# A change to a kernel

A Trainium2 kernel in Tile for eight cores. Each change is traced through the code before it is run; then its result is given, and at the end why.

## The inputs

From the reference program:

~~~python
kernel_name = 'mk_adaln_ffn_d2_seqx_r4_0bfec2'
~~~

The reference program's inputs, by name, type and shape, before any split over the cores:

~~~text
x: bfloat16 [64, 64, 1024]
cond_128: bfloat16 [64, 128]
fside_S_0: bfloat16 [64]
L0_cond_weight: bfloat16 [64, 16, 9]
L0_cond_c_weight: bfloat16 [64, 128]
L0_ffn_base_w: bfloat16 [1024, 1024]
L0_ffn_base_b: bfloat16 [1024]
L0_ffn_A: bfloat16 [64, 1024]
L0_ffn_B: bfloat16 [16, 1024, 64]
L0_ffn_router_w: bfloat16 [16, 1024]
L1_cond_W0: bfloat16 [128, 128]
L1_cond_b0: bfloat16 [128]
L1_cond_W1: bfloat16 [128, 128]
L1_cond_b1: bfloat16 [128]
L1_cond_W2: bfloat16 [128, 8]
L1_cond_b2: bfloat16 [8]
L1_cond_weight: bfloat16 [8, 64, 64, 1]
L1_cond_bias_k: bfloat16 [8, 64]
L1_ffn_base_W: bfloat16 [1024, 1024]
L1_ffn_gate_W: bfloat16 [28, 1024]
L1_ffn_lora_A: bfloat16 [28, 8, 1024]
L1_ffn_lora_B: bfloat16 [28, 1024, 8]
~~~

## The kernel

This version passes the check below.

~~~python
from concourse import bass, mybir
from concourse.libnrt import PhysicalAddress, get_dma_mask_from_physical, logical_to_physical_core_id
BF = mybir.dt.bfloat16
F32 = mybir.dt.float32
ALU = mybir.AluOpType
ACT = mybir.ActivationFunctionType
AX = mybir.AxisListType
CORES = ("core_a", "core_b", "hbm")
def input_shard_spec():
    return {
        "x": (CORES, None, None),
        "cond_128": (CORES, None),
        "L0_ffn_base_w": (CORES, None),
        "L0_ffn_A": (CORES, None),
        "L0_ffn_router_w": (CORES, None),
        "L0_ffn_B": (CORES, None, None),
        "L1_ffn_base_W": (CORES, None),
        "L1_ffn_gate_W": (None, CORES),
        "L1_ffn_lora_A": (None, None, CORES),
        "L1_ffn_lora_B": (None, CORES, None),
    }
def kernel(tc, ins, outs):
    nc = tc.nc
    out = outs[0]
    NT = 4
    with (
        nc.allow_low_precision("bf16 activations"),
        nc.allow_non_contiguous_dma("small strided loads"),
        tc.tile_pool(name="const", bufs=1) as cp,
        tc.tile_pool(name="work", bufs=2) as wp,
        tc.tile_pool(name="acc", bufs=4, space=bass.MemoryType.PSUM) as accp,
        tc.tile_pool(name="tp", bufs=2, space=bass.MemoryType.PSUM) as tpp,
        tc.tile_pool(name="sm", bufs=2, space=bass.MemoryType.PSUM) as smp,
    ):
        def acc():
            return accp.tile([128, 512], F32, tag="acc", name="acc")
        def tpb():
            return tpp.tile([128, 1024], BF, tag="tp", name="tpb")
        def sm():
            return smp.tile([128, 512], F32, tag="sm", name="smp")
        def accb():
            return accp.tile([128, 1024], BF, tag="acc", name="accb")
        def ct(shape, dt, name):
            return cp.tile(shape, dt, name=name, tag=name)
        xp = [ct([128, 1032], BF, f"xp{t}") for t in range(NT)]
        cw = ct([64, 144], BF, "cw")
        cwp = ct([64, 23, 16], BF, "cwp")
        nw = cp.tile([128, 1024], BF, name="nw", tag="n2k", bufs=4)
        nar = cp.tile([10, 1024], BF, name="nar", tag="n2k", bufs=4)
        nB = cp.tile([128, 2, 512], BF, name="nB", tag="n2k", bufs=4)
        nW = cp.tile([128, 1024], BF, name="nW", tag="n2k", bufs=4)
        nla = ct([112, 2, 128], BF, "nla")
        ng_ = ct([28, 128], BF, "ng")
        nlb = ct([28, 1024], BF, "nlb")
        nlT = ct([128, 8, 28], BF, "nlT")
        cnat = ct([8, 128], BF, "cnat")
        ccw = ct([64, 128], BF, "ccw")
        fsb = ct([128, 64], BF, "fsb")
        w0 = ct([128, 128], BF, "w0")
        w1 = ct([128, 128], BF, "w1")
        w2 = ct([128, 8], BF, "w2")
        b0 = ct([128, 1], BF, "b0")
        b1 = ct([128, 1], BF, "b1")
        b2 = ct([8, 8], BF, "b2")
        bk = ct([8, 64], BF, "bk")
        wd = ct([128, 4, 64], BF, "wd")
        wd2 = ct([128, 4, 2, 64], BF, "wd2")
        bbb = ct([128, 1024], BF, "bbb")
        T = ct([128, 2, 8, 64], BF, "T")
        ident = ct([128, 128], BF, "ident")
        i64 = ct([128, 64], BF, "i64")
        m16 = ct([128, 16], BF, "m16")
        mg8 = ct([128, 8], BF, "mg8")
        sel = ct([8, 4, 2, 64], BF, "sel")
        Sx = [ct([128, 8, 130], BF, f"Sx{t}") for t in range(NT)]
        BD = ct([128, 4, 128], BF, "BD")
        dum = ct([1, 8], BF, "dum")
        W1 = ct([128, 8, 1104], BF, "W1")
        W2 = ct([128, 8, 1024], BF, "W2")
        W3 = ct([128, 8, 1532], BF, "W3")
        S1 = ct([128, 1104], BF, "S1")
        S2 = ct([128, 1024], BF, "S2")
        S3 = ct([128, 1532], BF, "S3")
        OG = [ct([128, 7, 1024], BF, f"OG{t}") for t in range(NT)]
        ots = [ct([128, 1024], BF, f"ot{t}") for t in range(NT)]
        st = {}
        E = mybir.EngineType
        with tc.collective(
            replica_groups=[list(range(8))],
            shared_outs=[W1[:], W2[:], W3[:], *[o[:] for o in OG]],
            sems=12,
        ) as cc, tc.manual_schedule(engines={E.PE, E.DVE, E.Activation, E.Pool, E.SP}):
            xf = ins["x"].rearrange("n c l -> (n c) l")
            la = ins["L1_ffn_lora_A"].rearrange("e r d -> (e r) d")
            def ldx(t):
                nc.sync.dma_start(out=xp[t][:, 4:1028], in_=xf[t * 128:(t + 1) * 128, :])
            nc.sync.dma_start(out=cw[:], in_=ins["L0_cond_weight"].rearrange("o c k -> o (c k)"))
            nc.scalar.dma_start(out=nw[:], in_=ins["L0_ffn_base_w"][:, :])
            ldx(0)
            nc.scalar.dma_start(out=nar[0:8, :], in_=ins["L0_ffn_A"][:, :])
            nc.scalar.dma_start(out=nar[8:10, :], in_=ins["L0_ffn_router_w"][:, :])
            ldx(1)
            nc.gpsimd.memset(ident[:], 0.0)
            nc.gpsimd.affine_select(
                out=ident[:], in_=ident[:], compare_op=ALU.not_equal, fill=1.0, base=0,
                pattern=[[-1, 128]], channel_multiplier=1)
            nc.gpsimd.dma_start(out=cnat[:], in_=ins["cond_128"][:, :])
            nc.gpsimd.dma_start(out=ccw[:], in_=ins["L0_cond_c_weight"][:, :])
            nc.gpsimd.dma_start(out=fsb[:], in_=ins["fside_S_0"][:].partition_broadcast(128))
            nc.sync.dma_start(out=w0[:], in_=ins["L1_cond_W0"][:, :])
            nc.sync.dma_start(out=b0[:], in_=ins["L1_cond_b0"][:].unsqueeze(1))
            nc.sync.dma_start(out=w1[:], in_=ins["L1_cond_W1"][:, :])
            nc.sync.dma_start(out=b1[:], in_=ins["L1_cond_b1"][:].unsqueeze(1))
            ldx(2)
            nc.sync.dma_start(
                out=nB[:], in_=ins["L0_ffn_B"].rearrange("e (p i) r -> p e (i r)", i=8))
            ldx(3)
            nc.sync.dma_start(out=w2[:], in_=ins["L1_cond_W2"][:, :])
            nc.sync.dma_start(out=b2[:], in_=ins["L1_cond_b2"][:].partition_broadcast(8))
            nc.sync.dma_start(out=bk[:], in_=ins["L1_cond_bias_k"][:, :])
            nc.sync.dma_start(
                out=wd[:], in_=ins["L1_cond_weight"].rearrange("(h k) o i u -> (k o) h (i u)", k=2))
            nc.sync.dma_start(out=nW[:], in_=ins["L1_ffn_base_W"][:, :])
            nc.sync.dma_start(out=nla[:], in_=la.rearrange("(q p) d -> p q d", q=2))
            nc.sync.dma_start(out=ng_[:], in_=ins["L1_ffn_gate_W"][:, :])
            nc.sync.dma_start(out=nlb[:], in_=ins["L1_ffn_lora_B"].rearrange("e o r -> e (o r)"))
            nc.sync.dma_start(out=bbb[:], in_=ins["L0_ffn_base_b"][:].partition_broadcast(128))
            nc.vector.memset(dum[:], 0.0)
            nc.vector.memset(cwp[:], 0.0)
            for t in range(NT):
                nc.vector.memset(xp[t][:, 0:4], 0.0)
                nc.vector.memset(xp[t][:, 1028:1032], 0.0)
            nc.vector.memset(BD[:], 0.0)
            nc.scalar.activation(out=dum[:], in_=dum[:], func=ACT.Gelu)
            nc.gpsimd.memset(sel[:], 1.0)
            nc.gpsimd.affine_select(
                out=sel[:], in_=sel[:], compare_op=ALU.is_equal, fill=0.0, base=0,
                pattern=[[-2, 4], [-1, 2], [0, 64]], channel_multiplier=1)
            nc.gpsimd.memset(S3[96:128, 1276:1532], 0.0)
            nc.vector.tensor_copy(out=cwp[:, 7:16, :], in_=cw[:].rearrange("o (c k) -> o k c", k=9))
            nc.vector.tensor_tensor(out=i64[:], in0=ident[:, 0:64], in1=ident[:, 64:128], op=ALU.add)
            nc.vector.reduce_sum(out=m16[:], in_=ident[:].rearrange("p (g c) -> p c g", c=16), axis=AX.X)
            nc.vector.reduce_sum(out=mg8[:], in_=ident[:].rearrange("p (g c) -> p g c", c=16), axis=AX.X)
            pT = tpb()
            for u in range(16):
                nc.tensor.transpose(
                    pT[:, u * 64:(u + 1) * 64], cwp[:, u:u + 8, :].rearrange("o u c -> o (u c)"), ident[0:64, 0:64])
            nc.vector.tensor_copy(out=T[:].rearrange("p b u o -> p (b u o)"), in_=pT[:])
            p1 = accb()
            nwv = nw[:].rearrange("o (j p) -> o p j", p=8)
            narv = nar[:].rearrange("o (j p) -> o p j", p=8)
            for p in range(8):
                nc.tensor.transpose(p1[:, p * 128:(p + 1) * 128], nwv[:, 7 - p, :], ident[:])
            p1b = tpb()
            for p in range(8):
                nc.tensor.transpose(p1b[:, p * 10:(p + 1) * 10], narv[:, 7 - p, :], ident[0:10, 0:10])
            S1v = S1[:].rearrange("j (p f) -> j p f", p=8)
            p1v = p1[:].rearrange("j (p f) -> j p f", p=8)
            nc.scalar.copy(out=S1v[:, 0:4, 0:128], in_=p1v[:, 0:4])
            nc.vector.tensor_copy(out=S1v[:, 4:8, 0:128], in_=p1v[:, 4:8])
            nc.vector.tensor_copy(out=S1v[:, :, 128:138], in_=p1b[:, 0:80].rearrange("j (p f) -> j p f", p=8))
            for h in range(2):
                lo, hi = h * 552, (h + 1) * 552
                inc = cc.remote_dma_broadcast_einops(
                    W1[:, :, lo:hi], S1[:, lo:hi], remote_sem=cc.sems[h], repeat="R p f -> S p R f")
                cc.wait_inc(cc.sems[h], inc, acquire=[W1[:, :, lo:hi]])
            def shard2():
                p2 = accb()
                for i in range(8):
                    nc.tensor.transpose(p2[:, i * 128:(i + 1) * 128], nB2[:, i, :], ident[:])
                S2v = S2[:].rearrange("k (o i) -> k i o", i=8)
                p2v = p2[:].rearrange("k (i o) -> k i o", i=8)
                nc.scalar.copy(out=S2v[:, 0:4], in_=p2v[:, 0:4])
                nc.vector.tensor_copy(out=S2v[:, 4:8], in_=p2v[:, 4:8])
                inc = cc.remote_dma_broadcast_einops(W2[:], S2[:], remote_sem=cc.sems[2], repeat="R p f -> S p R f")
                cc.wait_inc(cc.sems[2], inc, acquire=[W2[:]])
            def shard3():
                p3 = accb()
                for c in range(8):
                    nc.tensor.transpose(p3[:, c * 128:(c + 1) * 128], nW[:, c * 128:(c + 1) * 128], ident[:])
                p3b = tpb()
                nlv = nlb[:].rearrange("e (o r) -> e r o", r=8)
                for r in range(8):
                    nc.tensor.transpose(p3b[:, 512 + r * 28:512 + (r + 1) * 28], nlv[:, r, :], ident[0:28, 0:28])
                for q in range(2):
                    nc.tensor.transpose(p3b[:, q * 112:(q + 1) * 112], nla[:, q, :], ident[0:112, 0:112])
                nc.tensor.transpose(p3b[:, 224:252], ng_[:], ident[0:28, 0:28])
                nc.vector.tensor_copy(out=nlT[:], in_=p3b[:, 512:736].rearrange("o (r e) -> o r e", r=8))
                nc.scalar.copy(out=S3[:, 0:512], in_=p3[:, 0:512])
                nc.vector.tensor_copy(out=S3[:, 512:1024], in_=p3[:, 512:1024])
                nc.scalar.copy(out=S3[:, 1024:1276], in_=p3b[:, 0:252])
            def shard3b():
                p3c = tpb()
                for q in range(2):
                    nc.tensor.transpose(
                        p3c[0:112, q * 128:(q + 1) * 128],
                        nlT[:, 4 * q:4 * q + 4, :].rearrange("o r e -> o (r e)"), ident[:])
                nc.vector.tensor_copy(out=S3[0:112, 1276:1532], in_=p3c[0:112, 0:256])
                inc = cc.remote_dma_broadcast_einops(W3[:], S3[:], remote_sem=cc.sems[3], repeat="R p f -> S p R f")
                cc.wait_inc(cc.sems[3], inc, acquire=[W3[:]])
            cT = ct([128, 72], BF, "cT")
            ctxb = ct([128, 8, 64], F32, "ctxb")
            def ctx():
                pc = tpb()
                nc.tensor.transpose(pc[:, 0:8], cnat[:], ident[0:8, 0:8])
                nc.tensor.transpose(pc[:, 8:72], ccw[:], ident[0:64, 0:64])
                nc.vector.tensor_copy(out=cT[:], in_=pc[:, 0:72])
                cTb = cp.tile([128, 8, 128], BF, name="cTb", tag="bb")
                nc.vector.tensor_copy(out=cTb[:], in_=cT[:, 0:8].unsqueeze(2).broadcast_to([128, 8, 128]))
                st["cTb"] = cTb
            def ctx2():
                px, cTb = acc(), st["cTb"]
                for n in range(8):
                    nc.tensor.matmul(px[:, n * 64:(n + 1) * 64], lhsT=cTb[:, n, :], rhs=cT[:, 8:72], start=True, stop=True)
                nc.vector.tensor_tensor(
                    out=ctxb[:], in0=px[:].rearrange("p (n o) -> p n o", n=8),
                    in1=fsb[:].unsqueeze(1).broadcast_to([128, 8, 64]), op=ALU.add)
            def mlp(i):
                w, b = ((w0, b0), (w1, b1))[i]
                h = cT[:, 0:8] if i == 0 else st["h"]
                ph = sm()
                nc.tensor.matmul(ph[:, 0:8], lhsT=w[:], rhs=h, start=True, stop=True)
                hT_ = ct([128, 8], BF, f"hmlp{i}")
                nc.scalar.activation(out=hT_[:], in_=ph[:, 0:8], func=ACT.Gelu, bias=b[:])
                st["h"] = hT_[:]
            def att_l():
                pa = sm()
                nc.tensor.matmul(pa[0:8, 0:8], lhsT=st["h"], rhs=w2[:], start=True, stop=True)
                al = ct([8, 8], F32, "al")
                nc.vector.tensor_tensor(out=al[:], in0=pa[0:8, 0:8], in1=b2[:], op=ALU.add)
                am = ct([8, 1], F32, "am")
                nc.vector.reduce_max(out=am[:], in_=al[:], axis=AX.X)
                nc.vector.tensor_scalar_mul(out=am[:], in0=am[:], scalar1=-1.0)
                ae = ct([8, 8], F32, "ae")
                asum = ct([8, 1], F32, "asum")
                nc.scalar.activation(out=ae[:], in_=al[:], func=ACT.Exp, bias=am[:], accum_out=asum[:])
                st["ae"] = ae, asum
            def att_s():
                ae, asum = st["ae"]
                nc.vector.reciprocal(out=asum[:], in_=asum[:])
                att = ct([8, 8], BF, "att")
                nc.vector.tensor_scalar_mul(out=att[:], in0=ae[:], scalar1=asum[:])
                st["att"] = att
            aggb = ct([128, 8, 64], F32, "aggb")
            attT = ct([8, 8], BF, "attT")
            D = ct([128, 4, 8, 64], BF, "D")
            def att_t():
                pt = tpb()
                nc.tensor.transpose(pt[0:8, 0:8], st["att"][:], ident[0:8, 0:8])
                nc.vector.tensor_copy(out=attT[:], in_=pt[0:8, 0:8])
                attTb = cp.tile([8, 8, 128], BF, name="attTb", tag="bb")
                nc.vector.tensor_copy(out=attTb[:], in_=attT[:].unsqueeze(2).broadcast_to([8, 8, 128]))
                st["attTb"] = attTb
            def att_b():
                ps = sm()
                for c in range(4):
                    nc.tensor.matmul(ps[:, c * 8:(c + 1) * 8], lhsT=sel[:, c, :, :].rearrange("k h o -> k (h o)"),
                                     rhs=attT[:], start=True, stop=True)
                pb = acc()
                for n in range(8):
                    nc.tensor.matmul(pb[:, n * 64:(n + 1) * 64], lhsT=st["attTb"][:, n, :], rhs=bk[:], start=True, stop=True)
                attb = ct([128, 4, 8], BF, "attb")
                nc.vector.tensor_copy(out=attb[:], in_=ps[:, 0:32].rearrange("p (c n) -> p c n", c=4))
                nc.scalar.copy(out=aggb[:], in_=pb[:].rearrange("p (n o) -> p n o", n=8))
                st["attb"] = attb
            def mix_d(c):
                nc.gpsimd.tensor_tensor(
                    out=D[:, c, :, :], in0=i64[:].unsqueeze(1).broadcast_to([128, 8, 64]),
                    in1=st["attb"][:, c, :].unsqueeze(2).broadcast_to([128, 8, 64]), op=ALU.mult)
            def mix_w():
                pg = acc()
                for c in range(4):
                    nc.tensor.matmul(pg[:], lhsT=wd2[:, c, :, :].rearrange("p d i -> p (d i)"),
                                     rhs=D[:, c, :, :].rearrange("p n o -> p (n o)"), start=(c == 0), stop=(c == 3))
                pgv = pg[:].rearrange("p (t n o) -> p t n o", t=4, n=2)
                nc.vector.tensor_copy(out=BD[0:64, :, 0:64], in_=pgv[0:64, :, 0, :])
                nc.scalar.copy(out=BD[64:128, :, 64:128], in_=pgv[64:128, :, 1, :])
            xb = [xp[t][:, 4:1028] for t in range(NT)]
            def bias_x(t):
                nc.gpsimd.tensor_tensor(out=xb[t], in0=xb[t], in1=bbb[:], op=ALU.add)
            hT = [ct([128, 8, 128], BF, f"hT{t}") for t in range(NT)]
            def conv_a(t):
                pq = accb()
                for q in range(8):
                    nc.tensor.transpose(pq[:, q * 128:(q + 1) * 128], xp[t][:, q:q + 1024:8], ident[:])
                xT = wp.tile([128, 8, 8, 16], BF, tag="xT", name="xT")
                pv = pq[:].rearrange("j (q n c) -> j q n c", q=8, n=8)
                xv = xT[:].rearrange("j n q c -> j q n c")
                ed = wp.tile([128, 8, 16], BF, tag="ed", name="ed")
                nc.vector.tensor_tensor(
                    out=ed[:], in0=xp[t][:, 1024:1032].unsqueeze(2).broadcast_to([128, 8, 16]),
                    in1=m16[:].unsqueeze(1).broadcast_to([128, 8, 16]), op=ALU.mult)
                nc.scalar.copy(out=xv[:, :, 0:4], in_=pv[:, :, 0:4])
                nc.vector.tensor_copy(out=xv[:, :, 4:8], in_=pv[:, :, 4:8])
                st["xT", t] = xT
                st["ed", t] = ed
            def conv_b(t):
                xT = st["xT", t]
                pq2 = tpb()
                for n in range(8):
                    nc.tensor.transpose(
                        pq2[:, n * 128:(n + 1) * 128], xT[:, n, :, :].rearrange("j q c -> j (q c)"), ident[:])
                pe = sm()
                nc.tensor.matmul(pe[:, 0:8], lhsT=st["ed", t][:].rearrange("p q c -> p (q c)"), rhs=mg8[:],
                                 start=True, stop=True)
                pv2 = pq2[:].rearrange("p (n j) -> p n j", n=8)
                nc.scalar.copy(out=Sx[t][:, 4:8, 0:128], in_=pv2[:, 4:8, :])
                nc.vector.tensor_copy(out=Sx[t][:, 0:4, 0:128], in_=pv2[:, 0:4, :])
                nc.vector.tensor_copy(out=Sx[t][:, :, 128:129], in_=pe[:, 0:8].unsqueeze(2))
            def conv_mm(t):
                for n in range(2):
                    po = acc()
                    for g in range(4):
                        for b in range(2):
                            nc.tensor.matmul(
                                po[:, g * 128:(g + 1) * 128].rearrange("j (p o) -> j p o", p=8),
                                lhsT=Sx[t][:, 4 * n + g, b:b + 128],
                                rhs=T[:, b, :, 16 * g:16 * g + 16], start=(b == 0), stop=(b == 1))
                    nc.vector.tensor_tensor(
                        out=hT[t][:, :, n * 64:(n + 1) * 64].rearrange("j p (g o) -> j g p o", g=4),
                        in0=po[:].rearrange("j (g p o) -> j g p o", g=4, p=8),
                        in1=ctxb[:, 2 * t + n, :].rearrange("j (g o) -> j g o", g=4).unsqueeze(2)
                        .broadcast_to([128, 4, 8, 16]),
                        op=ALU.add)
            conv_a(0)
            conv_a(1)
            ctx()
            conv_b(0)
            ctx2()
            mlp(0)
            conv_b(1)
            conv_mm(0)
            conv_a(2)
            mlp(1)
            nB2 = cp.tile([128, 8, 128], BF, name="nB2", tag="n2k", bufs=4)
            nc.gpsimd.tensor_copy(out=nB2[:].rearrange("p i (e r) -> p i e r", e=2),
                                  in_=nB[:].rearrange("p e (i r) -> p i e r", i=8))
            nc.gpsimd.tensor_copy(out=wd2[:], in_=wd[:].unsqueeze(2).broadcast_to([128, 4, 2, 64]))
            conv_mm(1)
            att_l()
            conv_b(2)
            shard2()
            conv_a(3)
            att_s()
            conv_mm(2)
            att_t()
            conv_b(3)
            att_b()
            conv_mm(3)
            bias_x(0)
            mix_d(0)
            mix_d(1)
            W1v = W1[:].rearrange("j r (p f) -> j r p f", p=8)
            x1 = [cp.tile([128, 1024], BF, name=f"x1{t}", tag="n2k", bufs=4) for t in range(NT)]
            yT = [ct([128, 8, 128], BF, f"yT{t}") for t in range(3)]
            def topk_gate(lg, n, eps, scale):
                m8 = wp.tile([128, 8], F32, tag="m8", name="m8")
                nc.vector.max(out=m8[:], in_=lg)
                nm = wp.tile([128, 1], F32, tag="nm", name="nm")
                nc.vector.tensor_scalar_mul(out=nm[:], in0=m8[:, 0:1], scalar1=-1.0)
                E = wp.tile([128, n], F32, tag=f"E{n}", name="E")
                Z = wp.tile([128, 1], F32, tag="Z", name="Z")
                Ev = E[:].rearrange("p (a b) -> p a b", b=lg.shape[2]) if len(lg.shape) == 3 else E[:]
                nc.scalar.activation(out=Ev, in_=lg, func=ACT.Exp, bias=nm[:], accum_out=Z[:])
                Em = wp.tile([128, n], F32, tag=f"Em{n}", name="Em")
                s = wp.tile([128, 1], F32, tag="s", name="s")
                Emv = Em[:].rearrange("p (a b) -> p a b", b=lg.shape[2]) if len(lg.shape) == 3 else Em[:]
                nc.vector.scalar_tensor_tensor(
                    out=Emv, in0=lg, scalar=m8[:, 1:2], in1=Ev, op0=ALU.is_ge, op1=ALU.mult, accum_out=s[:])
                if eps:
                    nc.vector.scalar_tensor_tensor(
                        out=s[:], in0=Z[:], scalar=eps, in1=s[:], op0=ALU.mult, op1=ALU.add)
                r = wp.tile([128, 1], F32, tag="r", name="r")
                nc.vector.reciprocal(out=r[:], in_=s[:])
                nc.vector.tensor_scalar_mul(out=r[:], in0=r[:], scalar1=scale)
                return Em, r
            def logits0(t):
                ps0 = sm()
                pv = ps0[:, 0:80].rearrange("p (r f) -> p r f", r=8)
                for p in range(8):
                    nc.tensor.matmul(pv, lhsT=hT[t][:, p, :], rhs=W1v[:, :, p, 128:138],
                                     start=(p == 0), stop=(p == 7))
                Em, r = topk_gate(pv[:, :, 8:10], 16, 1e-6, 0.5)
                hs = wp.tile([128, 64], BF, tag="hs", name="hs")
                nc.vector.tensor_scalar_mul(
                    out=hs[:].rearrange("p (a b) -> p a b", a=8), in0=pv[:, :, 0:8], scalar1=r[:])
                P = wp.tile([128, 16, 64], BF, tag="P", name="P")
                nc.vector.tensor_tensor(
                    out=P[:], in0=hs[:].unsqueeze(1).broadcast_to([128, 16, 64]),
                    in1=Em[:].unsqueeze(2).broadcast_to([128, 16, 64]), op=ALU.mult)
                st["P", t] = P
            def base0(t, h, ps):
                if (t, h) not in st:
                    st[t, h] = acc()
                av = st[t, h][:].rearrange("p (r f) -> p r f", r=4)
                for p in ps:
                    nc.tensor.matmul(av, lhsT=hT[t][:, p, :], rhs=W1v[:, 4 * h:4 * h + 4, p, 0:128],
                                     start=(p == 0), stop=False)
            def tr_p(t):
                P = st["P", t]
                pp = tpb()
                for c in range(8):
                    nc.tensor.transpose(pp[:, c * 128:(c + 1) * 128],
                                        P[:, 2 * c:2 * c + 2, :].rearrange("p e r -> p (e r)"), ident[:])
                PT = wp.tile([128, 8, 128], BF, tag="PT", name="PT")
                ppv = pp[:].rearrange("p (c m) -> p c m", c=8)
                nc.scalar.copy(out=PT[:, 4:8, :], in_=ppv[:, 4:8, :])
                nc.vector.tensor_copy(out=PT[:, 0:4, :], in_=ppv[:, 0:4, :])
                st["PT", t] = PT
            def delta0(t, h):
                PT, a = st["PT", t], st[t, h]
                for c in range(8):
                    nc.tensor.matmul(a[:], lhsT=PT[:, c, :], rhs=W2[:, c, h * 512:(h + 1) * 512],
                                     start=False, stop=(c == 7))
                nc.vector.tensor_tensor(out=x1[t][:, h * 512:(h + 1) * 512], in0=a[:],
                                        in1=xb[t][:, h * 512:(h + 1) * 512], op=ALU.add)
            def cond1(t):
                y = yT[t % 3]
                for h in range(2):
                    py = acc()
                    for c in range(4):
                        d = 4 * h + c
                        nc.tensor.matmul(py[:, c * 128:(c + 1) * 128], lhsT=x1[t][:, d * 128:(d + 1) * 128],
                                         rhs=BD[:, t, :], start=True, stop=True)
                    nc.vector.tensor_tensor(
                        out=y[:, 4 * h:4 * h + 4, :], in0=py[:].rearrange("p (c m) -> p c m", c=4),
                        in1=aggb[:, 2 * t:2 * t + 2, :].rearrange("p n o -> p (n o)").unsqueeze(1)
                        .broadcast_to([128, 4, 128]), op=ALU.add)
            def logits1(t):
                y = yT[t % 3]
                ps1 = sm()
                for c in range(8):
                    nc.tensor.matmul(ps1[:, 0:252], lhsT=y[:, c, :], rhs=W3[:, c, 1024:1276],
                                     start=(c == 0), stop=(c == 7))
                Em, r = topk_gate(ps1[:, 224:252], 28, 0.0, 2.0)
                G = wp.tile([128, 28], F32, tag="G", name="G")
                nc.vector.tensor_scalar_mul(out=G[:], in0=Em[:], scalar1=r[:])
                H = wp.tile([128, 8, 28], BF, tag="H", name="H")
                nc.vector.tensor_tensor(
                    out=H[:], in0=ps1[:, 0:224].rearrange("p (e r) -> p r e", e=28),
                    in1=G[:].unsqueeze(1).broadcast_to([128, 8, 28]), op=ALU.mult)
                st["H", t] = H
            def base1(t, i, w):
                n = w // 128
                a = acc()
                st["o", t, i] = a
                y = yT[t % 3]
                av = a[:, 0:w].rearrange("p (r f) -> p r f", r=n)
                for c in range(8):
                    nc.tensor.matmul(av, lhsT=y[:, c, :], rhs=W3[:, n * i:n * i + n, c * 128:(c + 1) * 128],
                                     start=(c == 0), stop=False)
            def tr_h(t):
                H = st["H", t]
                pp = tpb()
                for q in range(2):
                    nc.tensor.transpose(pp[0:112, q * 128:(q + 1) * 128],
                                        H[:, 4 * q:4 * q + 4, :].rearrange("p r e -> p (r e)"), ident[:])
                HT = wp.tile([112, 2, 128], BF, tag="HT", name="HT")
                nc.scalar.copy(out=HT[:], in_=pp[0:112, 0:256].rearrange("p (q m) -> p q m", q=2))
                st["HT", t] = HT
            def lora1(t, i, w):
                n = w // 128
                a, HT = st["o", t, i], st["HT", t]
                av = a[:, 0:w].rearrange("p (r f) -> p r f", r=n)
                for q in range(2):
                    nc.tensor.matmul(
                        av, lhsT=HT[:, q, :], rhs=W3[0:112, n * i:n * i + n, 1276 + q * 128:1276 + (q + 1) * 128],
                        start=False, stop=(q == 1))
                nc.vector.tensor_tensor(out=ots[t][:, w * i:w * i + w], in0=a[:, 0:w],
                                        in1=x1[t][:, w * i:w * i + w], op=ALU.add)
            def out1(t, i, w):
                base1(t, i, w)
                lora1(t, i, w)
            base0(0, 0, range(4))
            base0(0, 1, range(4))
            logits0(0)
            base0(0, 0, range(4, 8))
            base0(0, 1, range(4, 8))
            shard3()
            logits0(1)
            base0(1, 0, range(8))
            shard3b()
            tr_p(0)
            base0(1, 1, range(8))
            for t in (1, 2, 3):
                bias_x(t)
                if t < 3:
                    mix_d(t + 1)
            delta0(0, 0)
            tr_p(1)
            delta0(0, 1)
            logits0(2)
            delta0(1, 0)
            mix_w()
            delta0(1, 1)
            cond1(0)
            base0(2, 0, range(8))
            cond1(1)
            base0(2, 1, range(4))
            tr_p(2)
            base0(2, 1, range(4, 8))
            logits1(0)
            delta0(2, 0)
            delta0(2, 1)
            logits0(3)
            logits1(1)
            base1(0, 0, 512)
            tr_h(0)
            cond1(2)
            lora1(0, 0, 512)
            out1(0, 1, 512)
            base0(3, 0, range(8))
            logits1(2)
            base0(3, 1, range(4))
            tr_p(3)
            tr_h(1)
            base0(3, 1, range(4, 8))
            out1(1, 0, 512)
            out1(1, 1, 512)
            tr_h(2)
            out1(2, 0, 512)
            delta0(3, 0)
            delta0(3, 1)
            cond1(3)
            logits1(3)
            out1(2, 1, 512)
            base1(3, 0, 256)
            base1(3, 1, 256)
            tr_h(3)
            lora1(3, 0, 256)
            lora1(3, 1, 256)
            out1(3, 2, 256)
            out1(3, 3, 256)
            pieces = [(0, 0, 1024), (1, 0, 1024), (2, 0, 512), (2, 512, 512)]
            pieces += [(3, 256 * i, 256) for i in range(4)]
            pieces = [(t, lo, w, cc.sems[4 + k]) for k, (t, lo, w) in enumerate(pieces)]
            ov = out.rearrange("(r t n) c l -> r t (n c) l", r=8, t=NT)
            ovr = out.rearrange("(r t n) c l -> t (n c) r l", r=8, t=NT)
            def phys(arm, rank):
                return logical_to_physical_core_id(arm.logical - arm.logical % 8 + rank, arm.node_id_4)
            for arm in tc.SwitchCoreId([mybir.EngineType.Pool, mybir.EngineType.SP], n=256):
                rank = arm.logical % 8
                root = phys(arm, 0)
                if rank:
                    pa = PhysicalAddress.from_phys(root, node_id=arm.node_id_4)
                    for t, lo, w, sem in pieces:
                        cc.remote_dma(
                            OG[t][:, rank - 1, lo:lo + w], ots[t][:, lo:lo + w], remote_sem=sem,
                            pid=pa.pnc, routing_id=pa.rid,
                            dma_engine_mask=get_dma_mask_from_physical(arm.pa.phys, root))
                else:
                    inc = sum(bin(get_dma_mask_from_physical(phys(arm, r), root)).count("1") for r in range(1, 8))
                    for t, lo, w, sem in pieces:
                        nc.sync.dma_start(out=ov[0, t][:, lo:lo + w], in_=ots[t][:, lo:lo + w])
                        cc.wait_inc(sem, inc, acquire=[OG[t][:, :, lo:lo + w]])
                        nc.sync.dma_start(out=ovr[t][:, 1:8, lo:lo + w], in_=OG[t][:, :, lo:lo + w])
~~~

## The check

Each version is built for the chip and then run in the instruction-level simulator with its race detector on. The run must end, and the outputs must be finite and agree with the reference within bounds. A version can fail by a data race, a semaphore race, a deadlock, NaN or inf, wrong values, a read of memory that it has not written, or a refusal by the build. The simulator fills memory that was never written with NaN and refuses most reads of bytes that still belong to an earlier tile. Tile gives a tile its slot at its first write; tiles of one tag take their slots in the order in which the code first writes them, while other ready work may be reordered; a deadlock over slots is found when the kernel is built.

## Change 1, to the kernel above

~~~diff
--- before.py
+++ after.py
@@ -92,14 +92,14 @@
         ) as cc, tc.manual_schedule(engines={E.PE, E.DVE, E.Activation, E.Pool, E.SP}):
             xf = ins["x"].rearrange("n c l -> (n c) l")
             la = ins["L1_ffn_lora_A"].rearrange("e r d -> (e r) d")
-            def ldx(t):
-                nc.sync.dma_start(out=xp[t][:, 4:1028], in_=xf[t * 128:(t + 1) * 128, :])
-            nc.sync.dma_start(out=cw[:], in_=ins["L0_cond_weight"].rearrange("o c k -> o (c k)"))
-            nc.scalar.dma_start(out=nw[:], in_=ins["L0_ffn_base_w"][:, :])
-            ldx(0)
+            def ldx(eng, t):
+                eng.dma_start(out=xp[t][:, 4:1028], in_=xf[t * 128:(t + 1) * 128, :])
+            nc.sync.dma_start(out=nw[:], in_=ins["L0_ffn_base_w"][:, :])
+            nc.scalar.dma_start(out=cw[:], in_=ins["L0_cond_weight"].rearrange("o c k -> o (c k)"))
+            ldx(nc.sync, 0)
             nc.scalar.dma_start(out=nar[0:8, :], in_=ins["L0_ffn_A"][:, :])
             nc.scalar.dma_start(out=nar[8:10, :], in_=ins["L0_ffn_router_w"][:, :])
-            ldx(1)
+            ldx(nc.sync, 1)
             nc.gpsimd.memset(ident[:], 0.0)
             nc.gpsimd.affine_select(
                 out=ident[:], in_=ident[:], compare_op=ALU.not_equal, fill=1.0, base=0,
@@ -111,20 +111,11 @@
             nc.sync.dma_start(out=b0[:], in_=ins["L1_cond_b0"][:].unsqueeze(1))
             nc.sync.dma_start(out=w1[:], in_=ins["L1_cond_W1"][:, :])
             nc.sync.dma_start(out=b1[:], in_=ins["L1_cond_b1"][:].unsqueeze(1))
-            ldx(2)
-            nc.sync.dma_start(
-                out=nB[:], in_=ins["L0_ffn_B"].rearrange("e (p i) r -> p e (i r)", i=8))
-            ldx(3)
             nc.sync.dma_start(out=w2[:], in_=ins["L1_cond_W2"][:, :])
             nc.sync.dma_start(out=b2[:], in_=ins["L1_cond_b2"][:].partition_broadcast(8))
             nc.sync.dma_start(out=bk[:], in_=ins["L1_cond_bias_k"][:, :])
             nc.sync.dma_start(
                 out=wd[:], in_=ins["L1_cond_weight"].rearrange("(h k) o i u -> (k o) h (i u)", k=2))
-            nc.sync.dma_start(out=nW[:], in_=ins["L1_ffn_base_W"][:, :])
-            nc.sync.dma_start(out=nla[:], in_=la.rearrange("(q p) d -> p q d", q=2))
-            nc.sync.dma_start(out=ng_[:], in_=ins["L1_ffn_gate_W"][:, :])
-            nc.sync.dma_start(out=nlb[:], in_=ins["L1_ffn_lora_B"].rearrange("e o r -> e (o r)"))
-            nc.sync.dma_start(out=bbb[:], in_=ins["L0_ffn_base_b"][:].partition_broadcast(128))
             nc.vector.memset(dum[:], 0.0)
             nc.vector.memset(cwp[:], 0.0)
             for t in range(NT):
@@ -137,15 +128,6 @@
                 out=sel[:], in_=sel[:], compare_op=ALU.is_equal, fill=0.0, base=0,
                 pattern=[[-2, 4], [-1, 2], [0, 64]], channel_multiplier=1)
             nc.gpsimd.memset(S3[96:128, 1276:1532], 0.0)
-            nc.vector.tensor_copy(out=cwp[:, 7:16, :], in_=cw[:].rearrange("o (c k) -> o k c", k=9))
-            nc.vector.tensor_tensor(out=i64[:], in0=ident[:, 0:64], in1=ident[:, 64:128], op=ALU.add)
-            nc.vector.reduce_sum(out=m16[:], in_=ident[:].rearrange("p (g c) -> p c g", c=16), axis=AX.X)
-            nc.vector.reduce_sum(out=mg8[:], in_=ident[:].rearrange("p (g c) -> p g c", c=16), axis=AX.X)
-            pT = tpb()
-            for u in range(16):
-                nc.tensor.transpose(
-                    pT[:, u * 64:(u + 1) * 64], cwp[:, u:u + 8, :].rearrange("o u c -> o (u c)"), ident[0:64, 0:64])
-            nc.vector.tensor_copy(out=T[:].rearrange("p b u o -> p (b u o)"), in_=pT[:])
             p1 = accb()
             nwv = nw[:].rearrange("o (j p) -> o p j", p=8)
             narv = nar[:].rearrange("o (j p) -> o p j", p=8)
@@ -164,14 +146,33 @@
                 inc = cc.remote_dma_broadcast_einops(
                     W1[:, :, lo:hi], S1[:, lo:hi], remote_sem=cc.sems[h], repeat="R p f -> S p R f")
                 cc.wait_inc(cc.sems[h], inc, acquire=[W1[:, :, lo:hi]])
+                if h == 0:
+                    ldx(nc.gpsimd, 2)
+            nc.gpsimd.dma_start(
+                out=nB[:], in_=ins["L0_ffn_B"].rearrange("e (p i) r -> p e (i r)", i=8))
+            ldx(nc.gpsimd, 3)
+            nc.gpsimd.dma_start(out=nW[:], in_=ins["L1_ffn_base_W"][:, :])
+            nc.gpsimd.dma_start(out=nla[:], in_=la.rearrange("(q p) d -> p q d", q=2))
+            nc.gpsimd.dma_start(out=ng_[:], in_=ins["L1_ffn_gate_W"][:, :])
+            nc.gpsimd.dma_start(out=nlb[:], in_=ins["L1_ffn_lora_B"].rearrange("e o r -> e (o r)"))
+            nc.gpsimd.dma_start(out=bbb[:], in_=ins["L0_ffn_base_b"][:].partition_broadcast(128))
+            nc.vector.tensor_copy(out=cwp[:, 7:16, :], in_=cw[:].rearrange("o (c k) -> o k c", k=9))
+            nc.vector.tensor_tensor(out=i64[:], in0=ident[:, 0:64], in1=ident[:, 64:128], op=ALU.add)
+            nc.vector.reduce_sum(out=m16[:], in_=ident[:].rearrange("p (g c) -> p c g", c=16), axis=AX.X)
+            nc.vector.reduce_sum(out=mg8[:], in_=ident[:].rearrange("p (g c) -> p g c", c=16), axis=AX.X)
+            pT = tpb()
+            for u in range(16):
+                nc.tensor.transpose(
+                    pT[:, u * 64:(u + 1) * 64], cwp[:, u:u + 8, :].rearrange("o u c -> o (u c)"), ident[0:64, 0:64])
+            nc.vector.tensor_copy(out=T[:].rearrange("p b u o -> p (b u o)"), in_=pT[:])
             def shard2():
                 p2 = accb()
                 for i in range(8):
                     nc.tensor.transpose(p2[:, i * 128:(i + 1) * 128], nB2[:, i, :], ident[:])
                 S2v = S2[:].rearrange("k (o i) -> k i o", i=8)
                 p2v = p2[:].rearrange("k (i o) -> k i o", i=8)
-                nc.scalar.copy(out=S2v[:, 0:4], in_=p2v[:, 0:4])
-                nc.vector.tensor_copy(out=S2v[:, 4:8], in_=p2v[:, 4:8])
+                nc.scalar.mul(out=S2v[:, 0:4], in_=p2v[:, 0:4], mul=0.5)
+                nc.vector.tensor_scalar_mul(out=S2v[:, 4:8], in0=p2v[:, 4:8], scalar1=0.5)
                 inc = cc.remote_dma_broadcast_einops(W2[:], S2[:], remote_sem=cc.sems[2], repeat="R p f -> S p R f")
                 cc.wait_inc(cc.sems[2], inc, acquire=[W2[:]])
             def shard3():
@@ -195,7 +196,7 @@
                     nc.tensor.transpose(
                         p3c[0:112, q * 128:(q + 1) * 128],
                         nlT[:, 4 * q:4 * q + 4, :].rearrange("o r e -> o (r e)"), ident[:])
-                nc.vector.tensor_copy(out=S3[0:112, 1276:1532], in_=p3c[0:112, 0:256])
+                nc.vector.tensor_scalar_mul(out=S3[0:112, 1276:1532], in0=p3c[0:112, 0:256], scalar1=2.0)
                 inc = cc.remote_dma_broadcast_einops(W3[:], S3[:], remote_sem=cc.sems[3], repeat="R p f -> S p R f")
                 cc.wait_inc(cc.sems[3], inc, acquire=[W3[:]])
             cT = ct([128, 72], BF, "cT")
@@ -322,38 +323,10 @@
                         in1=ctxb[:, 2 * t + n, :].rearrange("j (g o) -> j g o", g=4).unsqueeze(2)
                         .broadcast_to([128, 4, 8, 16]),
                         op=ALU.add)
-            conv_a(0)
-            conv_a(1)
-            ctx()
-            conv_b(0)
-            ctx2()
-            mlp(0)
-            conv_b(1)
-            conv_mm(0)
-            conv_a(2)
-            mlp(1)
-            nB2 = cp.tile([128, 8, 128], BF, name="nB2", tag="n2k", bufs=4)
-            nc.gpsimd.tensor_copy(out=nB2[:].rearrange("p i (e r) -> p i e r", e=2),
-                                  in_=nB[:].rearrange("p e (i r) -> p i e r", i=8))
-            nc.gpsimd.tensor_copy(out=wd2[:], in_=wd[:].unsqueeze(2).broadcast_to([128, 4, 2, 64]))
-            conv_mm(1)
-            att_l()
-            conv_b(2)
-            shard2()
-            conv_a(3)
-            att_s()
-            conv_mm(2)
-            att_t()
-            conv_b(3)
-            att_b()
-            conv_mm(3)
-            bias_x(0)
-            mix_d(0)
-            mix_d(1)
             W1v = W1[:].rearrange("j r (p f) -> j r p f", p=8)
             x1 = [cp.tile([128, 1024], BF, name=f"x1{t}", tag="n2k", bufs=4) for t in range(NT)]
             yT = [ct([128, 8, 128], BF, f"yT{t}") for t in range(3)]
-            def topk_gate(lg, n, eps, scale):
+            def topk_gate(lg, n, eps):
                 m8 = wp.tile([128, 8], F32, tag="m8", name="m8")
                 nc.vector.max(out=m8[:], in_=lg)
                 nm = wp.tile([128, 1], F32, tag="nm", name="nm")
@@ -372,7 +345,6 @@
                         out=s[:], in0=Z[:], scalar=eps, in1=s[:], op0=ALU.mult, op1=ALU.add)
                 r = wp.tile([128, 1], F32, tag="r", name="r")
                 nc.vector.reciprocal(out=r[:], in_=s[:])
-                nc.vector.tensor_scalar_mul(out=r[:], in0=r[:], scalar1=scale)
                 return Em, r
             def logits0(t):
                 ps0 = sm()
@@ -380,7 +352,7 @@
                 for p in range(8):
                     nc.tensor.matmul(pv, lhsT=hT[t][:, p, :], rhs=W1v[:, :, p, 128:138],
                                      start=(p == 0), stop=(p == 7))
-                Em, r = topk_gate(pv[:, :, 8:10], 16, 1e-6, 0.5)
+                Em, r = topk_gate(pv[:, :, 8:10], 16, 1e-6)
                 hs = wp.tile([128, 64], BF, tag="hs", name="hs")
                 nc.vector.tensor_scalar_mul(
                     out=hs[:].rearrange("p (a b) -> p a b", a=8), in0=pv[:, :, 0:8], scalar1=r[:])
@@ -432,21 +404,20 @@
                 for c in range(8):
                     nc.tensor.matmul(ps1[:, 0:252], lhsT=y[:, c, :], rhs=W3[:, c, 1024:1276],
                                      start=(c == 0), stop=(c == 7))
-                Em, r = topk_gate(ps1[:, 224:252], 28, 0.0, 2.0)
-                G = wp.tile([128, 28], F32, tag="G", name="G")
-                nc.vector.tensor_scalar_mul(out=G[:], in0=Em[:], scalar1=r[:])
+                Em, r = topk_gate(ps1[:, 224:252], 28, 0.0)
                 H = wp.tile([128, 8, 28], BF, tag="H", name="H")
-                nc.vector.tensor_tensor(
-                    out=H[:], in0=ps1[:, 0:224].rearrange("p (e r) -> p r e", e=28),
-                    in1=G[:].unsqueeze(1).broadcast_to([128, 8, 28]), op=ALU.mult)
+                nc.vector.scalar_tensor_tensor(
+                    out=H[:], in0=ps1[:, 0:224].rearrange("p (e r) -> p r e", e=28), scalar=r[:],
+                    in1=Em[:].unsqueeze(1).broadcast_to([128, 8, 28]), op0=ALU.mult, op1=ALU.mult)
                 st["H", t] = H
-            def base1(t, i, w):
+            def base1(t, i, w, cs=range(8)):
                 n = w // 128
-                a = acc()
-                st["o", t, i] = a
+                if ("o", t, i) not in st:
+                    st["o", t, i] = acc()
+                a = st["o", t, i]
                 y = yT[t % 3]
                 av = a[:, 0:w].rearrange("p (r f) -> p r f", r=n)
-                for c in range(8):
+                for c in cs:
                     nc.tensor.matmul(av, lhsT=y[:, c, :], rhs=W3[:, n * i:n * i + n, c * 128:(c + 1) * 128],
                                      start=(c == 0), stop=False)
             def tr_h(t):
@@ -471,22 +442,50 @@
             def out1(t, i, w):
                 base1(t, i, w)
                 lora1(t, i, w)
+            conv_a(0)
+            conv_a(1)
+            ctx()
+            conv_b(0)
+            ctx2()
+            mlp(0)
+            conv_b(1)
+            conv_mm(0)
+            mlp(1)
+            conv_mm(1)
+            att_l()
+            conv_a(2)
+            att_s()
+            conv_b(2)
+            att_t()
+            conv_mm(2)
+            att_b()
             base0(0, 0, range(4))
             base0(0, 1, range(4))
+            nB2 = cp.tile([128, 8, 128], BF, name="nB2", tag="n2k", bufs=4)
+            nc.vector.tensor_copy(out=nB2[:].rearrange("p i (e r) -> p i e r", e=2),
+                                  in_=nB[:].rearrange("p e (i r) -> p i e r", i=8))
+            shard2()
+            conv_a(3)
             logits0(0)
+            conv_b(3)
             base0(0, 0, range(4, 8))
             base0(0, 1, range(4, 8))
-            shard3()
+            conv_mm(3)
+            nc.gpsimd.tensor_copy(out=wd2[:], in_=wd[:].unsqueeze(2).broadcast_to([128, 4, 2, 64]))
+            bias_x(0)
+            mix_d(0)
+            mix_d(1)
             logits0(1)
             base0(1, 0, range(8))
-            shard3b()
             tr_p(0)
             base0(1, 1, range(8))
+            shard3()
             for t in (1, 2, 3):
                 bias_x(t)
                 if t < 3:
                     mix_d(t + 1)
             delta0(0, 0)
+            shard3b()
             tr_p(1)
             delta0(0, 1)
             logits0(2)
@@ -504,10 +503,9 @@
             delta0(2, 1)
             logits0(3)
             logits1(1)
-            base1(0, 0, 512)
             tr_h(0)
             cond1(2)
-            lora1(0, 0, 512)
+            out1(0, 0, 512)
             out1(0, 1, 512)
             base0(3, 0, range(8))
             logits1(2)
@@ -521,9 +519,11 @@
             out1(2, 0, 512)
             delta0(3, 0)
             delta0(3, 1)
+            base1(2, 1, 512, range(4))
             cond1(3)
+            base1(2, 1, 512, range(4, 8))
             logits1(3)
-            out1(2, 1, 512)
+            lora1(2, 1, 512)
             base1(3, 0, 256)
             base1(3, 1, 256)
             tr_h(3)
~~~

### Trace

**Step 1. The hunks in order.**
- Loads: `nw` moves to SP and `cw` to Activation; `ldx(2)`, `ldx(3)`, `nB`, `nW`, `nla`, `ng_`, `nlb`, `bbb` leave SP for the Pool queue, after the first broadcasts. Tag `n2k`, tiles `xp[2]`, `xp[3]`.
- The `cwp`, `i64`, `m16`, `mg8`, `pT`, `T` block moves behind the S1 broadcasts. Tag `tp`: `p1b` now comes before `pT`.
- `shard2` scales S2 by 0.5; `shard3b` scales the lora part of S3 by 2.0; `topk_gate` loses `scale`.
- `logits1` drops `G` and uses one `scalar_tensor_tensor`.
- `base1` takes `cs` and keeps its tile in `st`.
- The conv calls move below the function definitions. `base0(0,*)` now precedes `shard2`, `conv_a(3)` and `conv_mm(3)`; the `nB2` copy goes to VectorE; `wd2`, `bias_x(0)` and `mix_d` come later.
- `shard3()` moves from before `logits0(1)` to after `base0(1, 1, range(8))`; `shard3b()` moves behind `delta0(0, 0)`.
- Tail: `base1(0,0)` joins `out1`; `base1(2,1)` is split around `cond1(3)`.

**Step 2. Pool loads.** Does any reader come before its writer? `ldx(nc.gpsimd, 2)` fills `xp[2][:, 4:1028]`, first read by `conv_a(2)`. `nB` is read by the `nB2` copy, `nW`, `nla`, `ng_` and `nlb` by `shard3`, and `bbb` by `bias_x(0)`. Each read comes later in the code under the same name. The pads written by `memset(xp[t][:, 0:4])` are disjoint from 4:1028. Plain copies from the GpSimd queue are legal. Could Pool block on the broadcasts? They need S1, which needs `ident` (Pool, earlier), `nw` and `nar`; none of these depends on the later Pool loads. Nothing circular is visible here.

**Step 3. The moved `T` block.** `cwp` is zeroed earlier, then copied from `cw`. `T` is first read in `conv_mm(0)`, `m16` in `conv_a(0)`, `mg8` in `conv_b(0)`, and `i64` in `mix_d(0)`. All are written before that in the code. Tag `tp` has two slots: `p1b` takes one and `pT` the other, and `p1b` is drained by the copy into `S1v[:, :, 128:138]`.

**Step 4. The scales.** Before, hs = `pv[:, :, 0:8]`·r·0.5, times W2. Now hs = `pv[:, :, 0:8]`·r, times 0.5·W2. The factor 0.5 is present once. Before, H carried 2.0; now S3 columns 1276:1532 carry 2.0, and `lora1` reads exactly `1276 + q * 128`. `base1` reads columns 0:1024 and is unscaled. Both factors are powers of two. The epsilon term is added into `s` before the reciprocal, so it is unaffected.

**Step 5. The fused H.** `in0` is PSUM `ps1[:, 0:224]` as [128, 8, 28], `in1` is `Em` in SBUF broadcast to the same shape, and the scalar is `r` in SBUF. Only one tensor input is from PSUM, within the limit that the Trainium skill's PSUM page gives for VectorE. The result equals `ps1[:, 0:224]`·r·Em.

**Step 6. Tag `n2k`, four slots.** `nw`, `nar`, `nB` and `nW` fill all four. `nB2` takes one that the S1 transposes released. `x1[0]` can take the other of `nw`/`nar`. `x1[1]` can take that of `nB` (after the `nB2` copy), `x1[2]` that of `nB2` (after `shard2`), and `x1[3]` that of `nW` (after `shard3`). All of those readers precede the respective `delta0` calls in the code. No loop here.

**Step 7. Tag `acc`, four PSUM slots, up to `base0(1,1)`.** `acc()` and `accb()` share the tag, with `bufs=4`.
- `conv_mm(2)`: two tiles, each drained by its VectorE add. `att_b`: `pb`, drained by the `aggb` copy.
- `base0(0, 0, range(4))`: `st[0,0]`, slot a. Its last reader is the add in `delta0(0, 0)`.
- `base0(0, 1, range(4))`: `st[0,1]`, slot b, held until `delta0(0, 1)`.
- `shard2` `p2`, `conv_a(3)` `pq`, and the two `po` of `conv_mm(3)` cycle through slots c and d; each is drained by copies or adds that do not depend on later acc tiles.
- `base0(1, 0, range(8))`: `st[1,0]`, slot c, held until `delta0(1, 0)`.
- `base0(1, 1, range(8))`: `st[1,1]`, slot d, held until `delta0(1, 1)`.

Four tiles are live and all four slots are taken.

**Step 8. The next request.** The code now calls `shard3()`, whose first line is `p3 = accb()`, followed by eight `nc.tensor.transpose(p3[...])`. Can any of the four slots be free? The earliest release is the last reader of `st[0,0]`: `in0=a[:]` in `delta0(0, 0)`, after its eight matmuls. That call stands after `shard3()`. The block runs under `tc.manual_schedule(engines={E.PE, E.DVE, E.Activation, E.Pool, E.SP})`, whose name and engine set indicate that PE keeps the written order. So the transposes into `p3` wait for a slot, and the matmuls of `delta0(0, 0)` that would free it stand behind them on the same PE queue. This is a cycle.

**Step 9. Did the passing order have this?** There `shard3()` came after `base0(0,*)` only. `p3` was the third live tile; then `base0(1,0)` took one slot and `base0(1,1)` reused p3's, giving four at most before `delta0(0,0)`. `shard3b` uses tag `tp`, not `acc`. The move alone raises the peak from four to five.

**Step 10. Could reordering rescue it?** `delta0(0,0)` opens no new acc tile, so a scheduler free to reorder PE could run it before `p3`'s first write. That would need PE and VectorE to be reordered despite the manual schedule. The printed call makes that unlikely, though its definition is not printed.

**Step 11. Tail.** `base1(2, 1, 512, range(4))` opens with `c == 0`. `cond1(3)` uses other acc tiles (other banks) and writes `yT[0]`, while `base1(2,1)` reads `yT[2]`. The second half continues without `start`, and `lora1` stops the group. At most three acc tiles are live. In `logits0`, tag `P` holds two tiles, and `tr_p(0)` and `tr_p(1)` precede `logits0(2)`. These are sound.

**Step 12. Weighing.** The data paths, scales and operands hold. The one fault is the fifth `acc` tile `p3`, asked for while `st[0,0]`, `st[0,1]`, `st[1,0]` and `st[1,1]` are all live, with their release behind it on PE. In written order it is met on every schedule, and a deadlock over slots is found at build. The forecast is a deadlock.

Verdict before the run: it deadlocks (chance of passing: 8 in 100).

### Result

The version deadlocked.

~~~text
concourse.bass_interp.DeadlockException: Deadlock detected!
Tile accb_644 (needed by I-645, InstMatmult from kernel.py::181) is waiting for a slot of tag 'acc' of pool 'acc' (bufs=4); all of that tag's slots are held by acc_477, acc_482, acc_614, acc_635.
If the tiles on a line above must be live at the same time, raise bufs= for their tag or give some of them another tag.
Core 0, ins I-646, InstMatmult from kernel.py::181 deadlocked waiting for instruction I-645, InstMatmult from kernel.py::181 to start in instruction I-646
Core 0, ins I-647, InstMatmult from kernel.py::181 deadlocked waiting for instruction I-645, InstMatmult from kernel.py::181 to start in instruction I-647
Core 0, ins I-649, InstMatmult from kernel.py::181 deadlocked waiting for instruction I-646, InstMatmult from kernels/tile_own_9
~~~

## Trying a fix

Step 8 found this fault. `accb_644` is `p3`, wanted by I-645; `acc_477`, `acc_482`, `acc_614` and `acc_635` match step 7's four accumulators. I-646, I-647 and I-649 queue behind; the last line is cut. The repair must open `p3` before `base0(1, 1, range(8))`, keeping `shard3()` late and `bufs=4`.

~~~diff
--- before.py
+++ after.py
@@ -479,6 +479,6 @@
             base0(1, 0, range(8))
             tr_p(0)
+            shard3()
             base0(1, 1, range(8))
-            shard3()
             for t in (1, 2, 3):
                 bias_x(t)
~~~

At `p3` only `st[0,0]`, `st[0,1]` and `st[1,0]` are live, so it takes the fourth slot. Its two copies into `S3` release that slot for `base0(1,1)` without waiting on later work. `p3b` uses tag `tp`, behind the drained tile of `tr_p(0)`. The count returns to four, and `mix_w` and the tail stay at or below four. Remaining risk is a race or value fault that the deadlock hid in the Pool loads or fused `H`. Chance of passing: 88 in 100.

The patched version passed the check.

The pass confirms that the build finds a slot for `p3` and that the change's other hunks hold together; no run tested those alone, and the patched version was not run on a chip. The patch cures the fault. It gives up one part of the change, `shard3()` behind `base0(1, 1, range(8))`, so `base0(1, 1, range(8))` now waits for `p3` to be drained. Directly after `delta0(0, 0)`, `shard3()` would likely find a slot too, so the words above that the repair must open `p3` before `base0(1, 1, range(8))` are too strict.

## Why change 1 failed

A tile waits at its first write until its tag has a free slot, so at least one slot must have a release that does not wait for that write, through data or through an engine's order. In change 1 all four slots of `acc` were held for adds in the `delta0` calls, and the matmuls that those adds read stood behind the first write of `p3` on PE. The rule comes from the message and the stated check. Before the change, `p3` was drained by its two copies into `S3` ahead of `base0(1, 1, range(8))`, and neither copy needed a later `acc` tile.

On a chip. The build stops while the instructions are being ordered, so no program exists and nothing reaches a chip.

The trace in hindsight. Steps 7, 8 and 9 decided it and hold. Step 8 inferred PE's fixed order from the name `manual_schedule`, and step 10 left it open with "its definition is not printed". The result settles that doubt for this version: no reordering of `delta0(0, 0)` rescued it. The patched version passed with the two calls swapped, which bears out the count. The message does not name the Python variables, but line 181 of the changed file is the transpose into `p3`. The gaps between the tile numbers also fit `st[0,0]`, `st[0,1]`, `st[1,0]` and `st[1,1]`: four matmuls lie between 477 and 482, and eight between 635 and 644.

To carry over. When a block that opens a tile is moved under `manual_schedule`, count the tiles of its tag still open at the new place. If they fill every slot, check that one of them can be released without waiting for the block's first write, through data or through the order on any engine.
